# A change to a kernel

A Trainium2 kernel in raw Bass. Each change is traced through the code before it is run; then its result is given, and at the end why.

## The inputs

From the reference program:

~~~python
kernel_name = 'mk_seq_postln_d1_jaxref_r2_486bb3'
~~~

The reference program's inputs, by name, type and shape:

~~~text
L0_attn_x: float32 [8, 1024, 512]
L0_attn_W_in: float32 [512, 2048]
L0_attn_b_in: float32 [2048]
L0_attn_conv_w: float32 [1024, 1, 4]
L0_attn_conv_b: float32 [1024]
L0_attn_A: float32 [1024, 16]
L0_attn_C: float32 [1024, 16]
L0_attn_Dp: float32 [1024]
L0_attn_W_out: float32 [1024, 512]
L0_attn_b_out: float32 [512]
L0_ffn_ln_gamma: float32 [512]
L0_ffn_ln_beta: float32 [512]
L0_ffn_fc1_q: int32 [512, 2048]
L0_ffn_fc1_scales: float32 [4, 2048]
L0_ffn_fc1_bias: float32 [2048]
L0_ffn_fc2_q: int32 [2048, 512]
L0_ffn_fc2_scales: float32 [16, 512]
L0_ffn_fc2_bias: float32 [512]
~~~

## The kernel

This version passes the check below. Parts that the changes do not touch are left out, as marked.

~~~python
from contextlib import ExitStack
import concourse.bass as bass
from concourse import mybir
F32 = mybir.dt.float32
F16 = mybir.dt.float16
I32 = mybir.dt.int32
ALU = mybir.AluOpType
ACT = mybir.ActivationFunctionType
P = 128
B, L, D = 8, 1024, 512
E, NS, KC = 1024, 16, 4
F, G = 2048, 128
T = 64
TOK = B * T
CHUNKS = L // T
TT = TOK // P
KD, KE, KF = D // P, E // P, F // P
PAD = KC - 1
W_SCALE = 64.0
C_SCALE = 16.0
GATE_SCALE = 2.0 * C_SCALE
EPS = 1e-5
COL_BIN = 0
COL_CW = COL_BIN + 2 * KE
COL_CB = COL_CW + KE * KC
COL_DP = COL_CB + KE
COL_GAM = COL_DP + KE
COL_BET = COL_GAM + KD
# ... lines 29 to 31 left out
NPAR = COL_S2 + KF * KD
LAG = 2
STEPS = KF + LAG
ACT_K = 3 * KF // 4
SEL_W = 2 * P - NS
CONV_B = 11
CONV_A = {3: 2, 4: 2, 5: 4, 6: 4, 7: 4, 8: 2}
STEP_U = 8
STEP_SEL = 9
CHAIN_A = {10: 6, 11: 7, 12: 6, 13: 7, 14: 5, 15: 6, 16: 4, 17: 6}
CHAIN_IN_B = (7, 4, 0, 6)
GATE_POOL = 4
STEP_R2 = 0
STEP_OUT = 5
STEP_X1B = 8
STEP_XB = 14
STEP_PREP = 14
STEP_PREP2 = 16
R_LOOP = (4, CHUNKS - 2)
def chain_in_a(s):
    a = sum(CHAIN_A.get(q, 0) for q in range(s))
    return a, a + CHAIN_A.get(s, 0)
CHAIN_B = sum(CHAIN_A.values())
assert CHAIN_B + sum(CHAIN_IN_B) == T
def conv_in_a(s, i):
    a, n = 2 * CONV_B + sum(CONV_A.get(q, 0) for q in range(s)), CONV_A.get(s, 0)
    return [(q // 10, q // 2 % 5, q % 2) for q in range(a + (n * i + 3) // 4, a + (n * (i + 1) + 3) // 4)]
def on_dve(k, m):
    return m < 2 or (m == 2 and k >= ACT_K)
def n_zdve(k, m):
    return 2 * k + max(0, k - ACT_K) + m + 1
def n_zact(k, m):
    return 2 * k + (m - 2) + 1 if k < ACT_K else 2 * ACT_K + (k - ACT_K) + 1
def n_zadd(k, m):
    return n_zact(k, m) - 2
def step_products(s, i):
    return [("fc1", (s, i))] * (s < KF) + [("fc2", (s - LAG, i))] * (s >= LAG)
def small_products(s):
    names = [("ch", 0)] if s == 0 else []
    if s % 2 == 1 and s < 2 * KE - 1:
        names.append(("ch", (s + 1) // 2))
    if s == STEP_U:
        names.append(("u", 0))
    if s == STEP_SEL:
        names.append(("select", 0))
    return names
ORDER = [item for s in range(STEPS) for item in
         [item for i in range(KD) for item in step_products(s, i)] + small_products(s)]
BANK = {item: n % 3 for n, item in enumerate(ORDER)}
N_ZDVE, N_ZACT, N_ZADD = n_zdve(KF - 1, 2), n_zact(KF - 1, 3), n_zadd(KF - 1, 3)
def seq_block_kernel(nc, xT_d, x_d, win_d, wout_d, q1_d, q2_d, par_d, bout_d, b2_d, a_d, ct_d,
                     selu_d, selh_d, ident_d, out_d):
    ctx = ExitStack()
    with ctx:
        def sb(name, shape, dt):
            return ctx.enter_context(nc.sbuf_tensor(name, shape, dt))
        def sem(name):
            return ctx.enter_context(nc.semaphore(name))
        win = sb("win", [P, 2, KD, 2 * E], F16)
        wout = sb("wout", [P, 2, KE, D], F16)
        q1 = sb("q1", [P, KD, F], F16)
# ... lines 93 to 104 left out
        xT_ring = sb("xT_ring", [P, 2, 2, KD, TOK], F16)
# ... lines 106 to 108 left out
        xT_raw = conv_acc[:, :, :, :].rearrange("p a b t -> p a (b t)")
# ... lines 110 to 132 left out
        acc_bank = [ctx.enter_context(nc.psum_tensor(f"acc{n}", [P, 512], F32)) for n in range(4)]
        work = [ctx.enter_context(nc.psum_tensor(f"work{n}", [P, 512], F32)) for n in range(4)]
        ZBANK, H_BANK = 3, 2
        XP_BANK = (3, 0, 3, 0, 3, 0, 0, 3)
        s_par = sem("params_loaded")
        s_const = sem("consts_loaded")
        s_stage = [sem(f"stage_loaded{n}") for n in range(2)]
        s_wconv_hi = sem("weights_hi_part")
        s_wconv = sem("weights_converted")
# ... lines 142 to 146 left out
        s_xhi = sem("xT_hi")
        s_xlo = sem("xT_lo")
# ... lines 149 to 201 left out
        s_out = sem("out_stored")
        stage = [x1b[:, :, :].rearrange("p a b -> p (a b)"), ffn_tmp[:, :, :].rearrange("p a b -> p (a b)")]
        ct_raw = zT[0:3 * NS, 0:2, :].rearrange("p a b -> p (a b)")
        def nth(chunk, per, n):
            return chunk * per + n
        def ran(chunk, n=1):
            return not isinstance(chunk, int) or chunk > 0 or (chunk == 0 and n > 0)
        def gated(s_pool, s_dve, c, e):
            if e < GATE_POOL:
# ... lines 211 to 218 left out
        def bank(*item):
            return work[BANK[item]]
        def col(c):
            return par[:, c:c + 1]
        def heads(ap):
            return ap.rearrange("p (b t) -> p b t", b=B)
        class Round:
            def __init__(self, r, odd=None):
                known = isinstance(r, int)
                odd = r % 2 if known else odd
                self.first, self.second = known and r == 0, known and r == 1
                self.slot_f, self.slot_m = odd, 1 - odd
                self.r, self.f, self.m, self.b, self.d = r, r, r - 1, r - 2, r - 3
                self.has_f, self.has_m, self.has_b, self.has_d = (
                    not known or 0 <= r - n < CHUNKS for n in range(4))
                self.has_next = not known or r + 1 < CHUNKS
        def rounds(eng, body):
            for r in range(R_LOOP[0]):
                body(Round(r))
            with eng.Fori(*R_LOOP, 2) as r:
                body(Round(r, 0))
                body(Round(r + 1, 1))
            for r in range(R_LOOP[1], CHUNKS + 3):
                body(Round(r))
        PIECES = [("win_x", 0), ("win_x", 1), ("win_z", 0), ("win_z", 1), ("wout", 0), ("wout", 1)] \
            + [("q1", g) for g in range(4)] + [("q2", g) for g in range(4)]
        N_FLOAT = 6
        def stage_src(kind, n):
            if kind == "win_x":
                return win_d[:, 2 * n:2 * n + 2, 0:E]
            if kind == "win_z":
                return win_d[:, 2 * n:2 * n + 2, E:2 * E]
            if kind == "wout":
                return wout_d[:, 4 * n:4 * n + 4, :]
            if kind == "q1":
                return q1_d[:, n, :]
            return q2_d[:, 4 * n:4 * n + 4, :]
        block = ctx.enter_context(nc.Block())
        @block.sync
        def _(sp):
            def load_xT(c, half):
                if half == 0:
                    if ran(c - 1):
                        sp.wait_ge(s_U_ps, nth(c - 1, 1, 1))
                else:
                    sp.wait_ge(s_xhi, nth(c, 4, 2))
                    sp.wait_ge(s_xlo, nth(c, 4, 2))
                sp.dma_start(xT_raw, xT_d[c][:, 2 * half:2 * half + 2, :]).then_inc(s_xraw, 16)
            def load_piece(n):
                kind, k = PIECES[n]
                if n >= N_FLOAT + 2:
                    sp.wait_ge(s_wq, n - 2 - N_FLOAT + 1)
                elif n >= 2:
                    sp.wait_ge(s_wconv, n - 2 + 1)
                dst = stage[n % 2]
                if n >= N_FLOAT:
                    dst = dst.bitcast(I32)
                src = stage_src(kind, k)
                if kind != "q1":
                    dst = dst.rearrange("p (a b) -> p a b", a=src.shape[1])
                sp.dma_start(dst, src).then_inc(s_stage[n % 2], 16)
            sp.dma_start(par[:, :], par_d).then_inc(s_par, 16)
            load_xT(0, 0)
            load_piece(0)
            load_xT(0, 1)
            load_piece(1)
            for dst, src in ((a_sb[:, :, :], a_d), (selu[:, :], selu_d), (selh[:, :, :, :], selh_d),
                             (ct_raw, ct_d), (ident[:, :], ident_d), (bout[:, :], bout_d), (b2h[:, :], b2_d)):
                sp.dma_start(dst, src).then_inc(s_const, 16)
            def body(R):
                if R.first:
                    for n in range(2, N_FLOAT):
                        load_piece(n)
                if R.second:
                    for n in range(N_FLOAT, len(PIECES)):
                        load_piece(n)
                if R.has_d:
                    sp.wait_ge(s_on, nth(R.d, 4, 4))
                    sp.dma_start(out_d[R.d], x1b[:, :, :]).then_inc(s_out, 16)
                if R.has_next:
                    load_xT(R.r + 1, 0)
                if R.has_m:
                    if ran(R.b):
                        sp.wait_ge(s_x1b, nth(R.b, 4, 4))
                    sp.dma_start(xr[:, :, :], x_d[R.m]).then_inc(s_xres_in, 16)
                if R.has_next:
                    load_xT(R.r + 1, 1)
            rounds(sp, body)
            sp.wait_ge(s_out, 16 * CHUNKS)
        @block.scalar
        def _(act):
            def x_hi(c, slot, k):
                if k % 2 == 0:
                    act.wait_ge(s_xraw, nth(c, 32, 16 * (k // 2 + 1)))
                    if ran(c - 2):
                        act.wait_ge(s_z_ps, nth(c - 2, 8, 8))
                nc.scalar.activation(xT_ring[:, slot, 0, k, :], xT_raw[:, k % 2, :], ACT.Copy).then_inc(s_xhi, 1)
            def xp_evac(c, e):
                act.wait_ge(s_xp_ps, nth(c, 8, e + 1))
                if ran(c - 1):
                    act.wait_ge(s_xc, nth(c - 1, 8, e + 1))
                nc.scalar.activation(xp[:, e, :, PAD:PAD + T], heads(work[XP_BANK[e]][:, :]), ACT.Identity,
                                     bias=col(COL_BIN + e), scale=1.0 / W_SCALE).then_inc(s_xp, 1)
            def xc_copy(c, e):
                act.wait_ge(s_conv, nth(c, 5 * KE, 10 * (e // 2) + 9 + e % 2))
                if ran(c - 1):
                    act.wait_ge(s_v, nth(c - 1, 8, e + 1))
                nc.scalar.activation(xc[:, e, :, :], xp[:, e, :, PAD:PAD + T], ACT.Copy).then_inc(s_xc, 1)
            def ln_apply(c, n, t, dst, src, done):
                act.wait_ge(s_nm[n], nth(c, 1, 1))
                nc.scalar.activation(dst[:, t, :], src[:, t, :], ACT.Identity, bias=nmr[:, n, t:t + 1],
                                     scale=rstd[:, n, t:t + 1]).then_inc(done, 1)
# ... lines 331 to 349 left out
            def silu(c, s):
                act.wait_ge(s_acc, nth(c, 3 * KF, 3 * s + 3))
                if s >= 2:
                    act.wait_ge(s_flo, nth(c, KF, s - 1))
                if s >= 3:
                    act.wait_ge(s_p2, nth(c, 4 * KF, 4 * (s - 2)))
                else:
                    if ran(c - 1):
                        act.wait_ge(s_p2, nth(c - 1, 4 * KF, 4 * (KF - 2 + s)))
                nc.scalar.activation(fs[:, s % 2, :], fa[:, s % 2, :], ACT.Silu).then_inc(s_silu, 1)
                nc.scalar.activation(f_ring[:, s % 3, 0, :], fa[:, s % 2, :], ACT.Silu).then_inc(s_fhi, 1)
# ... lines 361 to 374 left out
            def u_part_evac(c):
                act.wait_ge(s_u_ps, nth(c, 1, 1))
                nc.scalar.activation(u_part, bank("u", 0)[:, :], ACT.Copy).then_inc(s_upart, 1)
            def u_evac(c):
                act.wait_ge(s_U_ps, nth(c, 1, 1))
                if ran(c, 0):
                    act.wait_ge(s_h, nth(c, T + 1, 0))
                nc.scalar.activation(u_sb[:, :], bank("select", 0)[:, 0:T], ACT.Copy).then_inc(s_u, 1)
            def carry(c):
                if ran(c, 0):
                    act.wait_ge(s_h, nth(c, T + 1, 0))
                if ran(c - 1):
                    act.wait_ge(s_hlo, nth(c - 1, 1, 1))
                if ran(c - 1):
                    act.wait_ge(s_hhi, nth(c - 1, 1, 1))
                nc.scalar.activation(h_sb[:, 0:1], h_sb[:, T:T + 1], ACT.Copy).then_inc(s_h, 1)
            def h_step(c, t):
                if t == 0:
                    act.wait_ge(s_u, nth(c, 1, 1))
                act.wait_ge(s_h, nth(c, T + 1, t + 1))
                nc.scalar.activation(h_sb[:, t + 1:t + 2], h_sb[:, t:t + 1], ACT.Tanh,
                                     bias=u_sb[:, t:t + 1]).then_inc(s_h, 1)
            def h3_evac(c):
                act.wait_ge(s_h_ps, nth(c, 1, 1))
                if ran(c - 1):
                    act.wait_ge(s_c_ps, nth(c - 1, 8, 8))
                nc.scalar.activation(h3[:, :], work[H_BANK][0:3 * NS, :], ACT.Copy).then_inc(s_h3, 1)
            def gate_tanh(c, e):
                act.wait_ge(s_z_ps, nth(c, 8, e + 1))
                if e == 0:
                    if ran(c - 1):
                        act.wait_ge(*gated(s_yp, s_y, c - 1, KE - 1))
                else:
                    act.wait_ge(*gated(s_yp, s_y, c, e - 1))
                nc.scalar.activation(gth[:, :], work[ZBANK][:, :], ACT.Tanh,
                                     bias=bz_half[:, e:e + 1], scale=0.5 / W_SCALE).then_inc(s_th, 1)
                if e < GATE_POOL:
                    act.wait_ge(s_th, nth(c, 8, e + 1))
                    nc.scalar.activation(gth[:, :], gth[:, :], ACT.Copy, bias=1.0).then_inc(s_th1, 1)
            def y_hi(c, e):
                act.wait_ge(s_yp, nth(c, GATE_POOL, e + 1))
                if e >= 3 or ran(c - 1):
                    act.wait_ge(*ring_used(c, e))
                nc.scalar.activation(y_ring[:, e % 3, 0, :], gy[:, e % 2, :], ACT.Copy).then_inc(s_yha, 1)
            def body(R):
                for e in range(KE):
                    if R.has_m and e < len(CHAIN_IN_B):
                        at = CHAIN_B + sum(CHAIN_IN_B[:e])
                        for t in range(at, at + CHAIN_IN_B[e]):
                            h_step(R.m, t)
                    if R.has_f:
                        xp_evac(R.f, e)
                    if R.has_b and e == 1:
                        for t in range(TT):
                            ln_apply(R.b, 0, t, xr, xr, s_x1)
                    if R.has_m and e == 5:
                        h3_evac(R.m)
                    if R.has_b and e == 3:
                        for t in range(TT):
                            if t == 0:
                                if ran(R.d):
                                    act.wait_ge(s_flo, nth(R.d, KF, KF))
                            ln_apply(R.b, 1, t, nrm, xr, s_n)
                    if R.has_b and e in (5, 6):
                        for k in (2 * (e - 5), 2 * (e - 5) + 1):
                            nT_evac(R.b, k)
                for s in range(STEPS):
                    if R.has_b and s < KF:
                        fc1_first(R.b, s)
                    if R.has_f and s == STEP_U + 1:
                        u_part_evac(R.f)
                    if R.has_f and s == STEP_SEL + 1:
                        carry(R.f)
                        u_evac(R.f)
                    a, z = chain_in_a(s) if R.has_f else (0, 0)
                    if R.has_b and 1 <= s <= KF:
                        silu(R.b, s - 1)
                    if R.has_d and s in (STEP_OUT, STEP_OUT + 1):
                        for t in (2 * (s - STEP_OUT), 2 * (s - STEP_OUT) + 1):
                            ln_apply(R.d, 2, t, x1b, x1b, s_on)
                    if R.has_m and s % 2 == 1 and s < 2 * GATE_POOL:
                        y_hi(R.m, s // 2)
                    for t in range(a, z):
                        h_step(R.f, t)
                    if R.has_b and s >= LAG:
                        for m in range(2, KD):
                            if not on_dve(s - LAG, m):
                                fc2_read(R.b, s - LAG, m)
                    if R.has_m and (s == 0 or (s % 2 == 1 and s < 2 * KE - 1)):
                        gate_tanh(R.m, (s + 1) // 2)
                    if R.has_f and s % 2 == 0 and 2 <= s:
                        xc_copy(R.f, s // 2 - 1)
                    for half in range(2):
                        if R.has_next and s == (STEP_PREP, STEP_PREP2)[half]:
                            for k in (2 * half, 2 * half + 1):
                                x_hi(R.r + 1, R.slot_m, k)
            nc.scalar.preload_act_table_set("silu_and_others")
            for k in range(KD):
                x_hi(0, 0, k)
            act.wait_ge(s_par, 16)
            act.wait_ge(s_setup, 4)
            rounds(act, body)
        @block.vector
        def _(dve):
            def setup():
                dve.wait_ge(s_par, 16)
                nc.vector.tensor_scalar(bz_half, bz_half, 0.5, None,
                                        ALU.mult).then_inc(s_setup, 1)
                nc.vector.memset(xp[:, :, :, 0:PAD], 0.0).then_inc(s_setup, 1)
                nc.vector.memset(h_sb[:, T:T + 1], 0.0).then_inc(s_setup, 1)
                nc.vector.tensor_scalar(dp_sc, dp_sc, C_SCALE, None,
                                        ALU.mult).then_inc(s_setup, 1)
            def setup_ct():
                dve.wait_ge(s_const, 16 * 7)
                nc.vector.tensor_scalar(ct3[:, :], ct_raw, C_SCALE, None, ALU.mult).then_inc(s_ct, 1)
                dve.wait_ge(s_ct, 1)
                lo = slice(2 * NS, 3 * NS)
                nc.vector.scalar_tensor_tensor(ct3[lo, :], ct_raw[lo, :], C_SCALE, ct3[lo, :],
                                               ALU.mult, ALU.subtract).then_inc(s_ct, 1)
            def split_piece(n):
                kind, k = PIECES[n]
                dve.wait_ge(s_stage[n % 2], 16 * (n // 2 + 1))
                if kind == "wout":
                    hi, lo = (wout[:, q, 4 * k:4 * k + 4, :] for q in range(2))
                    raw = stage[n % 2].rearrange("p (a b) -> p a b", a=4)
                else:
                    at = 0 if kind == "win_x" else E
                    hi, lo = (win[:, q, 2 * k:2 * k + 2, at:at + E] for q in range(2))
                    raw = stage[n % 2].rearrange("p (a b) -> p a b", a=2)
                nc.vector.tensor_scalar(hi, raw, W_SCALE, None, ALU.mult).then_inc(s_wconv_hi, 1)
                dve.wait_ge(s_wconv_hi, n + 1)
                nc.vector.scalar_tensor_tensor(lo, raw, W_SCALE, hi, ALU.mult, ALU.subtract)\
                    .then_inc(s_wconv, 1)
            def conv_step(c, pair, j, i):
                per, at = 5 * KE, 10 * pair
                e = 2 * pair + i
                x, acc = xp[:, e], conv_acc[:, i]
                if j == 0:
                    dve.wait_ge(s_xp, nth(c, 8, e + 1))
                    if pair > 0:
                        dve.wait_ge(s_conv, nth(c, per, at - 1 + i))
                    else:
                        dve.wait_ge(s_xhi, nth(c, 4, 4))
                        dve.wait_ge(s_xlo, nth(c, 4, 4))
                    nc.vector.tensor_scalar(acc, x[:, :, 0:T], col(COL_CW + KC * e), col(COL_CB + e),
                                            ALU.mult, ALU.add).then_inc(s_conv, 1)
                    return
                dve.wait_ge(s_conv, nth(c, per, at + 2 * j - 1 + i))
                if j < KC - 1:
                    nc.vector.scalar_tensor_tensor(acc, x[:, :, j:j + T], col(COL_CW + KC * e + j), acc,
                                                   ALU.mult, ALU.add).then_inc(s_conv, 1)
                elif j == KC - 1:
                    nc.vector.tensor_copy(x[:, :, 0:PAD], x[:, :, T:T + PAD]).then_inc(s_conv, 1)
                else:
                    nc.vector.scalar_tensor_tensor(x[:, :, PAD:PAD + T], x[:, :, PAD:PAD + T],
                                                   col(COL_CW + KC * e + PAD), acc,
                                                   ALU.mult, ALU.add).then_inc(s_conv, 1)
            def ln_stats(c, n, src, src_sem, t):
                dve.wait_ge(src_sem, nth(c, 4, t + 1))
                nc.vector.bn_stats(stats[:, n // 2, t, :], src[:, t, :]).then_inc(s_st[n], 1)
            def ln_finish(c, n):
                for t in range(TT):
                    dve.wait_ge(s_setup, 4)
                    dve.wait_ge(s_st[n], nth(c, 4, t + 1))
                    nc.vector.bn_aggr(mv[:, n, t, :], stats[:, n // 2, t, :]).then_inc(s_mv[n], 1)
                dve.wait_ge(s_mv[n], nth(c, 4, 4))
                nc.vector.tensor_scalar(veps[:, n, :], mv[:, n, :, 1], EPS, None, ALU.add).then_inc(s_ve[n], 1)
            def ln_shift(c, n):
                dve.wait_ge(s_rs[n], nth(c, 1, 1))
                nc.vector.scalar_tensor_tensor(nmr[:, n, :], mv[:, n, :, 0], -1.0, rstd[:, n, :],
                                               ALU.mult, ALU.mult).then_inc(s_nm[n], 1)
            def residual(c, t):
# ... lines 547 to 550 left out
            def residual2(c, t):
                dve.wait_ge(s_zt_ps, nth(c, 4, t + 1))
                dve.wait_ge(s_x1b, nth(c, 4, t + 1))
                nc.vector.scalar_tensor_tensor(x1b[:, t, :], acc_bank[t][:, :], 0.5,
                                               x1b[:, t, :], ALU.mult, ALU.add).then_inc(s_r2, 1)
            def nT_lo(c, k):
                dve.wait_ge(s_nt, nth(c, 4, k + 1))
                nc.vector.tensor_tensor(nT[:, 1, k, :], tmp[:, k % 2, :], nT[:, 0, k, :], ALU.subtract)\
                    .then_inc(s_nlo, 1)
            def fc1_group(c, s, g):
                dve.wait_ge(s_p1, nth(c, 4 * KF, 4 * s + g + 1))
                if g == 1:
                    dve.wait_ge(s_a0, nth(c, KF, s + 1))
                else:
                    dve.wait_ge(s_acc, nth(c, 3 * KF, 3 * s + g - 1))
                nc.vector.scalar_tensor_tensor(fa[:, s % 2, :], bank("fc1", (s, g))[:, :],
                                               col(COL_S1 + KD * s + g), fa[:, s % 2, :],
                                               ALU.mult, ALU.add).then_inc(s_acc, 1)
            def fc2_add(c, k, m):
                dve.wait_ge(s_p2, nth(c, 4 * KF, 4 * k + m + 1))
                scale = col(COL_S2 + KD * k + m)
                src = bank("fc2", (k, m))
                if k == 0:
                    if ran(c - 1):
                        dve.wait_ge(s_zt_ps, nth(c - 1, 4, 4))
                    nc.vector.tensor_scalar(zT[:, m, :], src[:, :], scale, None, ALU.mult).then_inc(s_zd, 1)
                    return
                if m == 2 and k == ACT_K:
                    dve.wait_ge(s_zp, nth(c, N_ZADD, n_zadd(k - 1, m)))
                else:
                    dve.wait_ge(s_zd, nth(c, N_ZDVE, n_zdve(k - 1, m)))
                nc.vector.scalar_tensor_tensor(zT[:, m, :], src[:, :], scale, zT[:, m, :],
                                               ALU.mult, ALU.add).then_inc(s_zd, 1)
            def h_parts(c):
                dve.wait_ge(s_h, nth(c, T + 1, T + 1))
                if ran(c - 1):
                    dve.wait_ge(s_h_ps, nth(c - 1, 1, 1))
                nc.vector.tensor_copy(h_hi[:, :], h_sb[:, 1:T + 1]).then_inc(s_hhi, 1)
                dve.wait_ge(s_hhi, nth(c, 1, 1))
                nc.vector.tensor_tensor(h_lo[:, :], h_sb[:, 1:T + 1], h_hi[:, :], ALU.subtract).then_inc(s_hlo, 1)
            def gate_v(c, e):
                dve.wait_ge(s_xc, nth(c, 8, e + 1))
                dve.wait_ge(s_c_ps, nth(c, 8, e + 1))
                if ran(c, e - 1):
                    dve.wait_ge(s_ylo, nth(c, 8, e - 1))
                if e >= 2:
                    dve.wait_ge(*gated(s_yha, s_yhi, c, e - 2))
                nc.vector.scalar_tensor_tensor(heads(gy[:, e % 2, :]), xc[:, e, :, :], dp_sc[:, e:e + 1],
                                               heads(bank("ch", e)[:, :]), ALU.mult, ALU.add).then_inc(s_v, 1)
            def gate(c, e):
                dve.wait_ge(s_v, nth(c, 8, e + 1))
                dve.wait_ge(s_th, nth(c, 8, e + 1))
                nc.vector.scalar_tensor_tensor(gy[:, e % 2, :], gth[:, :], 1.0, gy[:, e % 2, :], ALU.add, ALU.mult)\
                    .then_inc(s_y, 1)
            def y_hi(c, e):
                dve.wait_ge(*gated(s_yp, s_y, c, e))
                if e >= 3 or ran(c - 1):
                    dve.wait_ge(*ring_used(c, e))
                nc.vector.tensor_copy(y_ring[:, e % 3, 0, :], gy[:, e % 2, :]).then_inc(s_yhi, 1)
            def conv_b(R, a, z):
                if R.has_f:
                    for n in range(a, z):
                        for i in range(2):
                            conv_step(R.f, n // 5, n % 5, i)
            def body(R):
                if R.has_b:
                    for t in range(TT):
                        residual(R.b, t)
                        ln_stats(R.b, 0, xr, s_r, t)
                    ln_finish(R.b, 0)
                if R.has_b:
                    ln_shift(R.b, 0)
                conv_b(R, 0, 1)
                if R.has_b:
                    for t in range(TT):
                        ln_stats(R.b, 1, xr, s_x1, t)
                    ln_finish(R.b, 1)
                conv_b(R, 1, 2)
                if R.has_b:
                    ln_shift(R.b, 1)
                conv_b(R, 2, 3)
                if R.has_m:
                    h_parts(R.m)
                conv_b(R, 3, 9)
                if R.has_b:
                    for k in range(2):
                        nT_lo(R.b, k)
                conv_b(R, 9, CONV_B)
                if R.has_b:
                    for k in range(2, KD):
                        nT_lo(R.b, k)
                for s in range(STEPS):
                    for i in range(KD):
                        if R.has_b and s < KF and i > 0:
                            fc1_group(R.b, s, i)
                        if R.has_b and s >= LAG and on_dve(s - LAG, i):
                            fc2_add(R.b, s - LAG, i)
                        if R.has_d and STEP_R2 <= s < STEP_R2 + TT:
                            if i == 1:
                                residual2(R.d, s - STEP_R2)
                            if i == 2:
                                ln_stats(R.d, 2, x1b, s_r2, s - STEP_R2)
                        if R.has_f:
                            for pair, j, tile in conv_in_a(s, i):
                                conv_step(R.f, pair, j, tile)
                        if R.has_m and s % 2 == 0 and GATE_POOL <= s // 2 < KE:
                            if i == 2:
                                gate(R.m, s // 2)
                            if i == 3:
                                y_hi(R.m, s // 2)
                    if R.has_d and s == STEP_R2 + TT - 1:
                        ln_finish(R.d, 2)
                    if R.has_d and s == STEP_R2 + TT:
                        ln_shift(R.d, 2)
                    if R.has_m and (s == 0 or (s % 2 == 1 and s < 2 * KE - 1)):
                        gate_v(R.m, (s + 1) // 2)
                if R.first:
                    for n in range(2, N_FLOAT):
                        split_piece(n)
                    setup_ct()
            setup()
            for n in range(2):
                split_piece(n)
            rounds(dve, body)
        @block.gpsimd
        def _(pool):
            def x_lo(c, slot, k):
                pool.wait_ge(s_xhi, nth(c, 4, k + 1))
                nc.gpsimd.tensor_tensor(xT_ring[:, slot, 1, k, :], xT_raw[:, k % 2, :], xT_ring[:, slot, 0, k, :],
                                        ALU.subtract).then_inc(s_xlo, 1)
            def x_bias(c, t):
                pool.wait_ge(s_xres_in, nth(c, 16, 16))
                nc.gpsimd.tensor_tensor(xr[:, t, :], xr[:, t, :], bout[:, :], ALU.add).then_inc(s_xb, 1)
            def ln_rstd(c, n):
                pool.wait_ge(s_ve[n], nth(c, 1, 1))
                nc.gpsimd.tensor_tensor(rstd[:, n, :], veps[:, n, :], neg_half[:, :], ALU.pow)\
                    .then_inc(s_rs[n], 1)
            def x1_bias(c, t):
                pool.wait_ge(s_x1, nth(c, 4, t + 1))
                if ran(c - 1):
                    pool.wait_ge(s_out, nth(c - 1, 16, 16))
                nc.gpsimd.tensor_tensor(x1b[:, t, :], xr[:, t, :], b2h[:, :], ALU.add).then_inc(s_x1b, 1)
            def silu_lo(c, s):
                pool.wait_ge(s_fhi, nth(c, KF, s + 1))
                nc.gpsimd.tensor_tensor(f_ring[:, s % 3, 1, :], fs[:, s % 2, :], f_ring[:, s % 3, 0, :],
                                        ALU.subtract).then_inc(s_flo, 1)
            def fc2_add(c, k, m):
                pool.wait_ge(s_za, nth(c, N_ZACT, n_zact(k, m)))
                if k >= 2:
                    pool.wait_ge(s_zp, nth(c, N_ZADD, n_zadd(k - 1, m)))
                nc.gpsimd.tensor_tensor(zT[:, m, :], zT[:, m, :], tmp[:, m - 2, :], ALU.add).then_inc(s_zp, 1)
            def gate(c, e):
                pool.wait_ge(s_v, nth(c, 8, e + 1))
                pool.wait_ge(s_th1, nth(c, GATE_POOL, e + 1))
                nc.gpsimd.tensor_tensor(gy[:, e % 2, :], gth[:, :], gy[:, e % 2, :], ALU.mult).then_inc(s_yp, 1)
            def y_lo(c, e):
                pool.wait_ge(*gated(s_yha, s_yhi, c, e))
                nc.gpsimd.tensor_tensor(y_ring[:, e % 3, 1, :], gy[:, e % 2, :], y_ring[:, e % 3, 0, :],
                                        ALU.subtract).then_inc(s_ylo, 1)
            def ffn_weights(n):
                kind, g = PIECES[n]
                pool.wait_ge(s_stage[n % 2], 16 * (n // 2 + 1))
                raw = stage[n % 2].bitcast(I32)
                dst = q1[:, g, :]
                if kind == "q2":
                    raw, dst = raw.rearrange("p (a b) -> p a b", a=4), q2[:, 4 * g:4 * g + 4, :]
                nc.gpsimd.tensor_scalar(dst, raw, -128.0, 1.0, ALU.add, ALU.mult).then_inc(s_wq, 1)
            def body(R):
                if R.has_b:
                    ln_rstd(R.b, 0)
                    ln_rstd(R.b, 1)
                for s in range(STEPS):
                    if R.second and s < len(PIECES) - N_FLOAT:
                        ffn_weights(N_FLOAT + s)
                    if R.has_b and 1 <= s <= KF:
                        silu_lo(R.b, s - 1)
                    if R.has_m and s % 2 == 0 and 2 * GATE_POOL <= s < 2 * KE:
                        y_lo(R.m, s // 2)
                    if R.has_b and s > LAG:
                        for m in range(2, KD):
                            if not on_dve(s - LAG, m):
                                fc2_add(R.b, s - LAG, m)
                    if R.has_m and s % 2 == 0 and s < 2 * GATE_POOL:
                        gate(R.m, s // 2)
                    if R.has_m and s % 2 == 1 and s < 2 * GATE_POOL:
                        y_lo(R.m, s // 2)
                    if R.has_d and s == STEP_R2 + TT - 1:
                        ln_rstd(R.d, 2)
                    if R.has_b and STEP_X1B <= s < STEP_X1B + TT:
                        x1_bias(R.b, s - STEP_X1B)
                    if R.has_m and STEP_XB <= s < STEP_XB + TT:
                        x_bias(R.m, s - STEP_XB)
                    for half in range(2):
                        if R.has_next and s == (STEP_PREP, STEP_PREP2)[half]:
                            for k in (2 * half, 2 * half + 1):
                                x_lo(R.r + 1, R.slot_m, k)
            nc.gpsimd.memset(neg_half[:, :], -0.5).then_inc(s_pool0, 1)
            for k in range(KD):
                x_lo(0, 0, k)
            pool.wait_ge(s_const, 16 * 7)
            nc.gpsimd.tensor_scalar(b2h[:, :], b2h[:, :], 0.5, 0.0, ALU.mult, ALU.add).then_inc(s_pool0, 1)
            pool.wait_ge(s_pool0, 2)
            rounds(pool, body)
        @block.tensor
        def _(pe):
            def three(out, lhs_hi, lhs_lo, rhs_hi, rhs_lo, start, stop):
                nc.tensor.matmul(out, lhs_hi, rhs_hi, start=start, stop=False)
                nc.tensor.matmul(out, lhs_hi, rhs_lo, start=False, stop=False)
                return nc.tensor.matmul(out, lhs_lo, rhs_hi, start=False, stop=stop)
            def in_proj(out, slot, e, k):
                w = slice(e * P, (e + 1) * P)
                return three(out, win[:, 0, k, w], win[:, 1, k, w], xT_ring[:, slot, 0, k, :],
                             xT_ring[:, slot, 1, k, :], k == 0, k == KD - 1)
            def x_proj(R, e):
                before = [q for q in range(e) if XP_BANK[q] == XP_BANK[e]]
                if before:
                    pe.wait_ge(s_xp, nth(R.f, 8, before[-1] + 1))
                elif XP_BANK[e] == ZBANK:
                    if ran(R.b):
                        pe.wait_ge(s_th, nth(R.b, 8, 8))
                for k in range(KD):
                    if e == 0:
                        pe.wait_ge(s_xhi, nth(R.f, 4, k + 1))
                        pe.wait_ge(s_xlo, nth(R.f, 4, k + 1))
                    mm = in_proj(work[XP_BANK[e]][:, :], R.slot_f, e, k)
                mm.then_inc(s_xp_ps, 1)
            def turn_back(R, t):
                pe.wait_ge(s_zd, nth(R.d, N_ZDVE, N_ZDVE))
                pe.wait_ge(s_zp, nth(R.d, N_ZADD, N_ZADD))
                if R.has_b:
                    pe.wait_ge(s_r, nth(R.b, 4, t + 1))
                else:
                    pe.wait_ge(s_r2, nth(R.d - 1, 4, 4))
                for k in range(KD):
                    mm = nc.tensor.transpose(acc_bank[t][:, k * P:(k + 1) * P], zT[:, k, t * P:(t + 1) * P],
                                             ident[:, :])
                mm.then_inc(s_zt_ps, 1)
            def norm_T(R, k):
                if k == 0:
                    pe.wait_ge(s_n, nth(R.b, 4, 4))
                elif k == 1:
                    if R.has_m:
                        pe.wait_ge(s_h3, nth(R.m, 1, 1))
                else:
                    pe.wait_ge(s_nt, nth(R.b, 4, k - 1))
                for t in range(TT):
                    mm = nc.tensor.transpose(work[1 + k % 2][:, t * P:(t + 1) * P], nrm[:, t, k * P:(k + 1) * P],
                                             ident[:, :])
                mm.then_inc(s_nt_ps, 1)
            def reader(R, kind, n):
# ... lines 801 to 807 left out
                if kind == "u" and R.has_f:
                    return s_upart, nth(R.f, 1, 1)
                if kind == "select" and R.has_f:
                    return s_u, nth(R.f, 1, 1)
            def bank_before(R, *item):
                for other in reversed(ORDER[:ORDER.index(item)]):
                    if BANK[other] == BANK[item] and reader(R, *other):
                        return reader(R, *other)
                if BANK[item] == 0:
                    return (s_xp, nth(R.f, 8, XP_BANK.index(0, 4) + 2)) if R.has_f else None
                return (s_nt, nth(R.b, 4, 4)) if R.has_b else (s_h3, nth(R.m, 1, 1)) if R.has_m else None
            def fc1(R, s, g):
                if s == 0:
# ... lines 821 to 828 left out
            def fc2(R, s, m):
                k = s - LAG
                if m == 0:
                    pe.wait_ge(s_fhi, nth(R.b, KF, k + 1))
                    pe.wait_ge(s_flo, nth(R.b, KF, k + 1))
                before = bank_before(R, "fc2", (k, m))
                if before:
                    pe.wait_ge(*before)
                w, out = q2[:, k, m * P:(m + 1) * P], bank("fc2", (k, m))[:, :]
                nc.tensor.matmul(out, w, f_ring[:, k % 3, 0, :], start=True, stop=False)
                nc.tensor.matmul(out, w, f_ring[:, k % 3, 1, :], start=False, stop=True).then_inc(s_p2, 1)
            def products(R, s, i):
                if not R.has_b:
                    return
                if s < KF:
                    fc1(R, s, i)
                if s >= LAG:
                    fc2(R, s, i)
            def u_proj(R):
                pe.wait_ge(s_conv, nth(R.f, 5 * KE, 5 * KE))
                before = bank_before(R, "u", 0)
                if before:
                    pe.wait_ge(*before)
                for e in range(KE):
                    q = 32 * (e % 4)
                    mm = nc.tensor.matmul(bank("u", 0)[q:q + 32, :], a_sb[:, e, :], xp[:, e, :, PAD:PAD + T],
                                          start=e < 4, stop=e >= 4, tile_position=(0, q))
                mm.then_inc(s_u_ps, 1)
            def u_select(R):
# ... lines 858 to 861 left out
                for b in range(B):
                    at = P - NS - NS * b
                    mm = nc.tensor.matmul(bank("select", 0)[:, 0:T], selu[:, at:at + P], u_part[:, b * T:(b + 1) * T],
                                          start=b == 0, stop=b == B - 1)
                mm.then_inc(s_U_ps, 1)
            def h_select(R):
                pe.wait_ge(s_hlo, nth(R.m, 1, 1))
                pe.wait_ge(s_hhi, nth(R.m, 1, 1))
                for b in range(B):
                    o = work[H_BANK][0:3 * NS, b * T:(b + 1) * T]
                    nc.tensor.matmul(o, selh[:, 0, b, :], h_hi[:, :], start=b == 0, stop=False,
                                     skip_group_check=True)
                    mm = nc.tensor.matmul(o, selh[:, 1, b, :], h_lo[:, :], start=False, stop=b == B - 1,
                                          skip_group_check=True)
                mm.then_inc(s_h_ps, 1)
            def z_proj(R, e, k):
                if k == 0:
                    if e >= 1:
                        pe.wait_ge(s_th, nth(R.m, 8, e))
                    elif R.has_f:
                        pe.wait_ge(s_xp, nth(R.f, 8, 8))
                    else:
                        if ran(R.b):
                            pe.wait_ge(s_th, nth(R.b, 8, 8))
                mm = in_proj(work[ZBANK][:, :], R.slot_m, KE + e, k)
                if k == KD - 1:
                    mm.then_inc(s_z_ps, 1)
# ... lines 889 to 896 left out
            def out_proj(R, k, t):
                c = R.m
                if t == 0:
                    pe.wait_ge(*gated(s_yha, s_yhi, c, k))
                    pe.wait_ge(s_ylo, nth(c, 8, k + 1))
                if k == 0:
                    if R.has_d:
                        pe.wait_ge(s_r2, nth(R.d, 4, t + 1))
                    elif R.has_b:
                        pe.wait_ge(s_r, nth(R.b, 4, t + 1))
                tok = slice(t * P, (t + 1) * P)
                mm = three(acc_bank[t][:, :], y_ring[:, k % 3, 0, tok], y_ring[:, k % 3, 1, tok],
                           wout[:, 0, k, :], wout[:, 1, k, :], k == 0, k == KE - 1)
                if k == KE - 1:
                    mm.then_inc(s_o_ps, 1)
                elif t == TT - 1:
                    mm.then_inc(s_ok, 1)
            def body(R):
                for e in range(KE):
                    if e == 1:
                        if R.has_m:
                            pe.wait_ge(s_upart, nth(R.m, 1, 1))
                            pe.wait_ge(s_u, nth(R.m, 1, 1))
                        if R.has_b:
                            pe.wait_ge(s_v, nth(R.b, 8, 8))
                        if R.has_d:
                            pe.wait_ge(s_zd, nth(R.d, N_ZDVE, N_ZDVE))
                            pe.wait_ge(s_za, nth(R.d, N_ZACT, N_ZACT))
                    if R.has_f:
                        x_proj(R, e)
                    if R.has_d and e == 4:
                        for t in range(TT):
                            turn_back(R, t)
                    if R.has_m and e == 5:
                        h_select(R)
                    if R.has_b and e in (5, 6):
                        for k in (2 * (e - 5), 2 * (e - 5) + 1):
                            norm_T(R, k)
                for i in range(4):
                    products(R, 0, i)
                if R.has_m:
                    for k in range(KD):
                        z_proj(R, 0, k)
                    ch_proj(R, 0)
                for e in range(1, KE + 1):
                    for i in range(4):
                        if e == 1:
                            products(R, 1, i)
                        if R.has_m and e < KE:
                            z_proj(R, e, i)
                        if R.has_m and e == KE and i > 0:
                            out_proj(R, KE - 2, i - 1)
                        if e > 1:
                            products(R, 2 * e - 1, i)
                    if R.has_m and e < KE:
                        ch_proj(R, e)
                    if R.has_f and 2 * e - 1 == STEP_SEL:
                        u_select(R)
                    for i in range(4):
                        if R.has_m and 2 <= e < KE:
                            out_proj(R, e - 2, i)
                        if R.has_m and e == KE and i < 3:
                            out_proj(R, KE - 2 + (i + 3) // 4, (i + 3) % 4)
                        products(R, 2 * e, i)
                    if R.has_f and 2 * e == STEP_U:
                        u_proj(R)
                for i in range(4):
                    if R.has_m and i < 2:
                        out_proj(R, KE - 1, i + 2)
                    products(R, STEPS - 1, i)
            pe.wait_ge(s_wconv, 2)
            pe.wait_ge(s_const, 16 * 7)
            body(Round(0))
            pe.wait_ge(s_wconv, N_FLOAT)
            pe.wait_ge(s_ct, 2)
            body(Round(1))
            pe.wait_ge(s_wq, len(PIECES) - N_FLOAT)
            for r in range(2, R_LOOP[0]):
                body(Round(r))
            with pe.Fori(*R_LOOP, 2) as r:
                body(Round(r, 0))
                body(Round(r + 1, 1))
            for r in range(R_LOOP[1], CHUNKS + 3):
                body(Round(r))
def kernel(**inputs):
# ... lines 982 to 985 left out
    def rows(a, n):
        return a.reshape(n, P, -1).transpose(1, 0, 2)
# ... lines 988 to 991 left out
    A = v["L0_attn_A"]
# ... lines 993 to 1025 left out
    for name, a in arrays.items():
        a = np.ascontiguousarray(a)
        feed[f"{name}_dram"] = a
        args.append(nc.dram_tensor(f"{name}_dram", a.shape, mybir.dt.from_np(a.dtype), kind="ExternalInput").ap())
    args.append(nc.dram_tensor("out_dram", (CHUNKS, P, TT, D), F32, kind="ExternalOutput").ap())
# ... lines 1031 to 1035 left out
~~~

## The check

Each version is built for the chip and then run in the instruction-level simulator with its race detector on. The run must end, and the outputs must be finite and agree with the reference within bounds. A version can fail by a data race, a semaphore race, a deadlock, NaN or inf, wrong values, a read of memory that it has not written, or a refusal by the build. The simulator fills memory that was never written with NaN and refuses most reads of bytes that still belong to an earlier tile.

## Change 1, to the kernel above

~~~diff
--- before.py
+++ after.py
@@ -44,7 +44,7 @@
 STEP_R2 = 0
 STEP_OUT = 5
 STEP_X1B = 8
-STEP_XB = 14
+STEP_XB = 13
 STEP_PREP = 14
 STEP_PREP2 = 16
 R_LOOP = (4, CHUNKS - 2)
@@ -454,6 +454,10 @@
                             ln_apply(R.d, 2, t, x1b, x1b, s_on)
                     if R.has_m and s % 2 == 1 and s < 2 * GATE_POOL:
                         y_hi(R.m, s // 2)
+                    for half in range(2):
+                        if R.has_next and s == (STEP_PREP, STEP_PREP2)[half]:
+                            for k in (2 * half, 2 * half + 1):
+                                x_hi(R.r + 1, R.slot_m, k)
                     for t in range(a, z):
                         h_step(R.f, t)
                     if R.has_b and s >= LAG:
@@ -464,10 +468,6 @@
                         gate_tanh(R.m, (s + 1) // 2)
                     if R.has_f and s % 2 == 0 and 2 <= s:
                         xc_copy(R.f, s // 2 - 1)
-                    for half in range(2):
-                        if R.has_next and s == (STEP_PREP, STEP_PREP2)[half]:
-                            for k in (2 * half, 2 * half + 1):
-                                x_hi(R.r + 1, R.slot_m, k)
             nc.scalar.preload_act_table_set("silu_and_others")
             for k in range(KD):
                 x_hi(0, 0, k)
@@ -505,6 +505,10 @@
                 dve.wait_ge(s_wconv_hi, n + 1)
                 nc.vector.scalar_tensor_tensor(lo, raw, W_SCALE, hi, ALU.mult, ALU.subtract)\
                     .then_inc(s_wconv, 1)
+            def x_lo(c, slot, k):
+                dve.wait_ge(s_xhi, nth(c, 4, k + 1))
+                nc.vector.tensor_tensor(xT_ring[:, slot, 1, k, :], xT_raw[:, k % 2, :], xT_ring[:, slot, 0, k, :],
+                                        ALU.subtract).then_inc(s_xlo, 1)
             def conv_step(c, pair, j, i):
                 per, at = 5 * KE, 10 * pair
                 e = 2 * pair + i
@@ -645,6 +649,9 @@
                             fc1_group(R.b, s, i)
                         if R.has_b and s >= LAG and on_dve(s - LAG, i):
                             fc2_add(R.b, s - LAG, i)
+                        for half in range(2):
+                            if R.has_next and s == (STEP_PREP, STEP_PREP2)[half] + 1 and i in (1, 2):
+                                x_lo(R.r + 1, R.slot_m, 2 * half + i - 1)
                         if R.has_d and STEP_R2 <= s < STEP_R2 + TT:
                             if i == 1:
                                 residual2(R.d, s - STEP_R2)
@@ -670,14 +677,12 @@
                     setup_ct()
             setup()
             for n in range(2):
+                for k in (2 * n, 2 * n + 1):
+                    x_lo(0, 0, k)
                 split_piece(n)
             rounds(dve, body)
         @block.gpsimd
         def _(pool):
-            def x_lo(c, slot, k):
-                pool.wait_ge(s_xhi, nth(c, 4, k + 1))
-                nc.gpsimd.tensor_tensor(xT_ring[:, slot, 1, k, :], xT_raw[:, k % 2, :], xT_ring[:, slot, 0, k, :],
-                                        ALU.subtract).then_inc(s_xlo, 1)
             def x_bias(c, t):
                 pool.wait_ge(s_xres_in, nth(c, 16, 16))
                 nc.gpsimd.tensor_tensor(xr[:, t, :], xr[:, t, :], bout[:, :], ALU.add).then_inc(s_xb, 1)
@@ -740,13 +745,7 @@
                         x1_bias(R.b, s - STEP_X1B)
                     if R.has_m and STEP_XB <= s < STEP_XB + TT:
                         x_bias(R.m, s - STEP_XB)
-                    for half in range(2):
-                        if R.has_next and s == (STEP_PREP, STEP_PREP2)[half]:
-                            for k in (2 * half, 2 * half + 1):
-                                x_lo(R.r + 1, R.slot_m, k)
             nc.gpsimd.memset(neg_half[:, :], -0.5).then_inc(s_pool0, 1)
-            for k in range(KD):
-                x_lo(0, 0, k)
             pool.wait_ge(s_const, 16 * 7)
             nc.gpsimd.tensor_scalar(b2h[:, :], b2h[:, :], 0.5, 0.0, ALU.mult, ALU.add).then_inc(s_pool0, 1)
             pool.wait_ge(s_pool0, 2)
~~~

### Trace

1. The diff, hunk by hunk.
   - `STEP_XB = 13`: Pool issues `x_bias` (reads and writes `xr`, waits `s_xres_in`) one step earlier.
   - ACT: the `x_hi(R.r + 1, ...)` block (reads `xT_raw`, writes `xT_ring[.., 0, k]`, waits `s_xraw` and `s_z_ps`, increments `s_xhi`) moves ahead of `h_step`, `fc2_read`, `gate_tanh` and `xc_copy` in the same step.
   - DVE: a new `x_lo` (reads `xT_raw` and the hi part, writes `xT_ring[.., 1, k]`, waits `s_xhi`, increments `s_xlo`).
   - DVE body: `x_lo` at s = 15 (k = 0, 1) and s = 17 (k = 2, 3), at i = 1 and i = 2.
   - DVE prologue: `x_lo(0, 0, k)` two at a time before each `split_piece(n)`, n = 0, 1.
   - Pool: `x_lo` is removed from its definition, body and prologue.

2. `x_bias` at steps 13 to 16. SP issues the `xr` DMA after `s_x1b >= nth(R.b, 4, 4)`, and Pool makes those four increments at steps 8 to 11. Step 13 comes after step 11. The DMA also follows `load_xT(R.r + 1, 0)`, which waits `s_U_ps` of chunk r, from PE step 9. Nothing there needs Pool step 13, so the earlier place closes in a steady round.

3. ACT order in a middle round, r = 6. `x_hi(7, ., 0)` at s = 14 waits `s_xraw >= nth(7, 32, 16)` = 240 and `s_z_ps >= nth(5, 8, 8)` = 48. The last z product comes from PE at e = 7, and `gate_tanh(5, 7)` at ACT s = 13 already waited for it. Could the bank read now behind `x_hi` block its supplier? `fc2_read(., 12, 3)` now follows it, but the DMA for half 0 needs only `s_on` (steps 5, 6) and `s_U_ps` (step 9). No cycle at s = 14.

4. ACT at s = 16, same round. `x_hi(7, ., 2)` waits `s_xraw` 256. SP issues that DMA after `s_xhi` and `s_xlo` reach nth(7, 4, 2) = 30. The second `x_lo` is now at DVE s = 15, i = 2, behind `fc1_group(., 15, 2)` and `fc2_add(., 13, 2)`.
   - With `n % 3` banks, step 15 runs fc1(15,0), fc2(13,0), fc1(15,1), fc2(13,1), fc1(15,2), fc2(13,2).
   - The bank of fc1(15,1) was last fc2(12,3), read by ACT at s = 14. fc2(13,1) follows fc1(15,0), whose ACT read `fc1_first` is called at s = 15. The others have DVE readers.
   - Nothing printed needs ACT past its `silu` of s = 16. `fc1`, `fc1_first` and `fc2_read` are left out in part.
   
   The steady round closes.

5. Races on the moved subtraction. The `xT_ring` lo slot is protected through `s_xhi`, since `x_hi` waited for `s_z_ps` of chunk c - 2. The next write to `xT_raw` is the half 1 DMA, which waits `s_xlo`. `conv_acc` shares the bytes, and `conv_step` with pair 0 and j = 0 waits `s_xhi` and `s_xlo` at nth(c, 4, 4), so even the same-engine reuse has a completion wait. `s_xlo` still gets four increments per chunk from one engine. The operands are SBUF on DVE, which is legal.

6. Prologue. SP issues params, `load_xT(0, 0)`, `load_piece(0)`, then `load_xT(0, 1)` waiting `s_xhi` and `s_xlo` at 2, then `load_piece(1)`. DVE does `setup`, `x_lo` 0 and 1, `split_piece(0)`, `x_lo` 2 and 3, `split_piece(1)`. Each wait finds its supplier earlier, so chunk 0 starts. After it `s_xhi` = 4, `s_xlo` = 4, `s_wconv` = 2 and `s_xraw` = 32.

7. Round 0 differs from the others because of `R.first`. On SP the body begins with
   `for n in range(2, N_FLOAT): load_piece(n)`
   and `load_piece` has `elif n >= 2: sp.wait_ge(s_wconv, n - 2 + 1)`. With `N_FLOAT = 6` the thresholds are n = 2: 1, n = 3: 2, n = 4: 3, n = 5: 4. Only afterwards comes `if R.has_next: load_xT(R.r + 1, 0)`.
   The prologue leaves `s_wconv` at 2, so pieces 2 and 3 go out and SP stops at piece 4 until `s_wconv` is 3.

8. Who raises `s_wconv` to 3? Only `split_piece` on DVE increments it. `split_piece(2)` stands in `if R.first: for n in range(2, N_FLOAT): split_piece(n)`, after the whole `for s in range(STEPS)` loop of DVE's round 0. `STEPS = 18`, so s = 15 and s = 17 come first.

9. Does DVE reach that point now? In round 0 `R.has_next` is true (1 < 16), so at s = 15, i = 1 DVE issues `x_lo(1, 1, 0)`, waiting `s_xhi >= nth(1, 4, 1)` = 5. The count is 4. The fifth increment is `x_hi(1, 1, 0)` on ACT at s = 14, which waits `s_xraw >= nth(1, 32, 16)` = 48. The count is 32, and the DMA that would raise it is `load_xT(1, 0)`, behind `load_piece(4)` on SP.
   The chain is: DVE `x_lo` needs ACT `x_hi`, which needs SP `load_xT(1, 0)`, which stands behind SP's wait for `s_wconv` 3, which needs DVE `split_piece(2)`, behind DVE `x_lo`. The cycle is closed with printed lines only.

10. Could anything let it escape? `has_b` and `has_m` are false in round 0, but the added `x_lo` tests only `has_next`. No other engine increments `s_wconv`, and the engines take their waits in program order. Before the change the waiting `x_lo` was on Pool, so DVE ran through to `split_piece(2)` and freed SP. ACT's move does not matter to this cycle: `x_hi` at either place in s = 14 waits the same count.

11. Weighing. Steps 2 to 6 close: ring, alias and bank order hold in steady rounds. Steps 7 to 9 give a circular wait on every schedule, in the first round, before chunk 1 is loaded and before any output is stored. PE also stays at `pe.wait_ge(s_wconv, N_FLOAT)` after its round 0. The forecast is a hang, with DVE, ACT and SP waiting on each other.

Verdict before the run: it deadlocks (chance of passing: 2 in 100).

### Result

The version deadlocked.

~~~text
DeadlockException: Deadlock detected!
simulate(): machine quiescent with 30 timeline(s) still parked — deadlock:
  core 0 I-10219: parked on SemWait { wait: SyncWait { sync_type: semaphore, id: 102, ant_name: Some("stage_loaded0"), wait_mode: sem_ge_imm, wait_value: Some(64), wait_reg: None }, receive_overhead_ns: 35 }
  core 0 I-12008: parked on SemWait { wait: SyncWait { sync_type: semaphore, id: 105, ant_name: Some("weights_converted"), wait_mode: sem_ge_imm, wait_value: Some(6), wait_reg: None }, receive_overhead_ns: 12 }
  core 0 I-324: parked on SemWait { wait: SyncWait { sync_type: semaphore, id: 110, ant_name: Some("xT_loaded"), wait_mode: sem_ge_imm, wait_value: Some(48), wait_reg: None }, receive_overhead_ns: 8 }
[cut]
~~~

## Trying a fix

Steps 7 to 9 found this cycle: ACT's `xT_loaded` wait for 48 is `x_hi(1, 1, 0)`, PE's `weights_converted` wait for 6 is `N_FLOAT`, and Pool's `stage_loaded0` wait for 64 is piece 6. The message is cut. Round 0's splits must precede DVE's added `x_lo`.

~~~diff
--- before.py
+++ after.py
@@ -644,4 +644,8 @@
                     for k in range(2, KD):
                         nT_lo(R.b, k)
+                if R.first:
+                    for n in range(2, N_FLOAT):
+                        split_piece(n)
+                    setup_ct()
                 for s in range(STEPS):
                     for i in range(KD):
@@ -672,8 +676,4 @@
                     if R.has_m and (s == 0 or (s % 2 == 1 and s < 2 * KE - 1)):
                         gate_v(R.m, (s + 1) // 2)
-                if R.first:
-                    for n in range(2, N_FLOAT):
-                        split_piece(n)
-                    setup_ct()
             setup()
             for n in range(2):
~~~

Pieces 2 to 5 need only `s_wconv`, raised by the preceding splits, so DVE can free SP before its step 15. SP then issues `load_xT(1, 0)`, ACT runs `x_hi`, and `x_lo` follows. `setup_ct` needs only the seven constant loads. The splits write weights that PE does not read in round 0. The remaining risks are a later cycle through left-out lines, or an order that Pool's `x_lo` used to supply; the printed waits show neither. Chance of passing: 87 in 100.

The patched version passed the check.

The pass confirms that the cycle is gone and that all rounds end without a reported race; the patched version was not run on a chip. The patch cures the fault and keeps the change. It adds an order in round 0: the remaining convolution steps now stand behind four splits and `setup_ct`. By the printed waits the block could also stand inside the step loop, after step 8 and before the `x_lo` of step 15 (not run).

## Why change 1 failed

The rule comes from the code: a wait that cannot reach its count without an increment that stands behind it, through the program orders and waits of the engines, never ends. Before the change `x_lo` waited on Pool, so DVE ran through its step loop to `split_piece(2)` and freed SP. A chip would hang as well by the same semaphore waits (not run).

The trace in hindsight. The cause is the one traced. Steps 7 to 9 decided it, and their counts hold. The message confirms ACT's wait from step 9 and PE's from step 11; its Pool wait was not forecast but follows, since SP never loads piece 6. The waits of SP and DVE are not among the printed lines of the message; they follow from the code. Step 4 partly rested on the left-out `fc1`, `fc1_first` and `fc2_read`. The failing run stops in the first rounds and settles nothing about steady rounds; the patched version keeps the DVE `x_lo`, the ACT order and `STEP_XB = 13` there and passes the simulator.

To carry over. When work that waits on a load moves to another engine, trace the first round with its one-time setup. Check that the new engine does not hold, behind that wait, the increment that lets the loading queue reach the load.
